# A change to a kernel

A Trainium2 kernel in raw Bass. Each change is traced through the code before it is run; then its result is given, and at the end why.

## The inputs

The reference program's inputs, by name, type and shape:

~~~text
L0_attn_x: float32 [32, 256, 128]
L0_attn_w_qkv: float32 [384, 128]
L0_attn_b_qkv: float32 [384]
L0_attn_w1_write: float32 [64, 128]
L0_attn_w2_write: float32 [64, 128]
L0_attn_w1_read: float32 [64, 128]
L0_attn_w2_read: float32 [64, 128]
L0_attn_w_out: float32 [128, 128]
L0_attn_b_out: float32 [128]
L0_attn_decay_logits: float32 [16]
L0_attn_bias_scale: float32 [16]
L0_ffn_Wg: float32 [128, 8]
L0_ffn_W1: float32 [8, 128, 256]
L0_ffn_W2: float32 [8, 128, 256]
L0_ffn_W3: float32 [8, 256, 128]
L0_c: float32 [32, 128]
L0_wmod: float32 [128, 768]
~~~

## The kernel

This version passes the check below. Parts that the changes do not touch are left out, as marked.

~~~python
import concourse.bass as bass
from concourse import mybir
from contextlib import ExitStack
fp32 = mybir.dt.float32
f32r = mybir.dt.float32r
bf16 = mybir.dt.bfloat16
i32 = mybir.dt.int32
u32 = mybir.dt.uint32
ALU = mybir.AluOpType
ACT = mybir.ActivationFunctionType
AX = mybir.AxisListType
P = 128
NB, T, D = 32, 256, 128
H, DH, PD = 16, 8, 4
NT = T // P
E, HF = 8, 256
NS, NM, NR = 6, 14, 6
# ... lines 18 to 20 left out
ROW = D + 2
TILES = 136
RING = 16
# ... lines 24 to 26 left out
RAW0 = NS * NM
TOP = NS * NV
# ... lines 29 to 33 left out
        self.sem, self.per = sem, per
def wait(eng, signal, batch, k=None):
    value = batch * signal.per + (signal.per if k is None else k)
    if not isinstance(value, int) or value > 0:
        eng.wait_ge(signal.sem, value)
# ... lines 39 to 77 left out
def build(nc, x, w_qkv, b_qkv, w1_write, w2_write, w1_read, w2_read, w_out, b_out,
          decay_logits, bias_scale, Wg, W1, W2, W3, c, wmod, out):
    with ExitStack() as whole:
# ... lines 81 to 83 left out
        def sem(name):
            held.append(nc.alloc_semaphore(name=name))
            return held[-1]
# ... lines 87 to 92 left out
        def signal(name, per=1):
            return Signal(sem(name), per)
# ... lines 95 to 98 left out
        tile_no = sb(whole, "tile_no", [1, TILES])
        pads = sb(whole, "pads", [P, 16, ROW])
        xg = nc.dram_tensor("xg", (XROWS, ROW), fp32).ap()
        yab = nc.dram_tensor("yab", (YROWS, D), fp32).ap()
        kq_rows = [nc.dram_tensor(f"kq_rows{n}", (2, TOP, H, T), bf16).ap() for n in range(2)]
        mod_rows = nc.dram_tensor("mod_rows", (NB, 3 * D), fp32).ap()
        mod = sb(whole, "mod", [P, 6, NB])
        ident = sb(whole, "ident", [P, P])
# ... lines 107 to 120 left out
        ebase = a("ebase", [P, E])
        trib = a("trib", [P, P], bf16)
# ... lines 123 to 128 stand in the diff
        attend(nc, whole, attention, sb, sem, signal, locals())
        attention.close()
        release(mark)
        experts(nc, whole, sb, sem, signal, locals())
def setup(nc, stack, sem, sb, v):
    x, mod, ident = v["x"], v["mod"], v["ident"]
    w_proj, decay = v["w_proj"], v["decay"]
    with stack:
# ... lines 137 to 150 left out
        e_i = s("e_i", [P, E], i32); eb_i = s("eb_i", [P, E], i32); ec_i = s("ec_i", [P, E], i32); no_i = s("no_i", [1, TILES], i32)
# ... lines 152 to 159 left out
        pool_step, ident_ok, cols_ok = (sem(n) for n in ("pool_step", "ident_ok", "cols_ok"))
# ... lines 161 to 165 left out
        with nc.Block() as block:
            @block.sync
            def _(sp):
                sp.dma_start(wq_raw[:], v["w_qkv"].rearrange("(m p) d -> p m d", p=P)).then_inc(ld_w, 16)
                for n, w in enumerate(("w1_write", "w1_read", "w2_write", "w2_read")):
                    sp.dma_start(wl_raw[:, n, :], v[w]).then_inc(ld_w, 16)
                sp.dma_start(wo_raw[:], v["w_out"]).then_inc(ld_w, 16)
                for n in range(8):
                    k = NB * NT // 8
                    sp.dma_start(v["x_all"][:, n * k * D:(n + 1) * k * D].rearrange("p (n d) -> p n d", d=D), xd[:, n * k:(n + 1) * k, :]).then_inc(ld_x, 16)
                sp.wait_ge(ld_x, 128)
            @block.gpsimd
            def _(pool):
                n = [0]
                def step(ins):
                    ins.then_inc(pool_step, 1)
                    n[0] += 1
                    pool.wait_ge(pool_step, n[0])
# ... lines 184 to 186 left out
                step(nc.gpsimd.iota(dist_i[:], pattern=[[1, P]], base=0, channel_multiplier=-1))
                nc.gpsimd.tensor_scalar(dist[:], dist_i[:], 0.0, None, ALU.max)
                step(nc.gpsimd.iota(steps_i[:, 0, :], pattern=[[-1, P]], base=P, channel_multiplier=0))
                step(nc.gpsimd.iota(steps_i[:, 1, :], pattern=[[1, P]], base=0, channel_multiplier=0))
                nc.gpsimd.tensor_copy(v["line_decay"][:], steps_i[0:6 * H]).then_inc(cols_ok, 1)
                step(nc.gpsimd.iota(e_i[:], pattern=[[1, E]], base=0, channel_multiplier=0))
# ... lines 193 to 198 left out
                nc.gpsimd.iota(no_i[:], pattern=[[1, TILES]], base=0, channel_multiplier=0)
                nc.gpsimd.memset(tri0[:], 1.0)
                step(nc.gpsimd.iota(ec_i[:], pattern=[[CAP, E]], base=0, channel_multiplier=1))
# ... lines 202 to 204 left out
                step(nc.gpsimd.affine_select(out=tri1[:], in_=tri0[:], compare_op=ALU.is_gt, fill=0.0, base=0,
                                             pattern=[[1, P]], channel_multiplier=-1))
                nc.gpsimd.tensor_copy(v["trib"][:], tri1[:])
                step(nc.gpsimd.memset(v["pads"][:], 0.0))
                step(nc.gpsimd.iota(v["pads"][:, :, D:D + 1].bitcast(i32), pattern=[[P, 16], [0, 1]], base=2 * NB * T,
                                    channel_multiplier=1))
                step(nc.gpsimd.memset(mask0[:], 0.0))
                step(nc.gpsimd.affine_select(out=mask1[:], in_=mask0[:], compare_op=ALU.is_ge, fill=MASK, base=0,
                                             pattern=[[-1, P]], channel_multiplier=1))
                nc.gpsimd.tensor_copy(v["causal"][:], mask1[:])
# ... lines 215 to 225 stand in the diff
                pool.wait_ge(setup_done, 1)
            @block.tensor
            def _(pe):
                pe.wait_ge(ident_ok, 1)
                pe.wait_ge(ld_c, 16 * 2)
                nc.tensor.transpose(tC[:, 256:256 + NB], c_raw[:], ident[0:NB, 0:NB]).then_inc(cT_ok, 1)
                pe.wait_ge(ld_w, 16 * 6)
                for m in range(3):
                    nc.tensor.transpose(tA[:, m * P:(m + 1) * P], wq_raw[:, m, :], ident[:])
                nc.tensor.transpose(tA[:, 3 * P:4 * P], wo_raw[:], ident[:])
                for n in range(4):
                    last = nc.tensor.transpose(tB[:, n * 64:(n + 1) * 64], wl_raw[:, n, :], ident[0:64, 0:64])
                last.then_inc(wT_ok, 1)
                pe.wait_ge(az_ok, 2)
                for n in range(2):
                    nc.tensor.matmul(tD[:, n:n + 1], bias_turned[:, n], ident[:, 0:1], start=True, stop=True)
                nc.tensor.matmul(tD[:, 2:3], bias_qkv[:, 2 * D:3 * D], ident[:, 0:1], start=True, stop=True)
                nc.tensor.matmul(tD[0:6 * H, 3:4], log_rep[:].rearrange("p c h -> p (c h)"), ident[:, 0:1],
# ... lines 244 to 252 left out
                for n, m in enumerate((3, 4, 5)):
# ... lines 254 to 256 left out
            def _(act):
                act.dma_start(c_raw[:], v["c"]).then_inc(ld_c, 16)
                act.dma_start(wmod_sb[:], v["wmod"]).then_inc(ld_c, 16)
                act.dma_start(logit[:], v["decay_logits"].rearrange("(a n) -> a n", a=1).broadcast_to([P, H])).then_inc(ld_d, 16)
                act.dma_start(bscale[:], v["bias_scale"].rearrange("(a n) -> a n", a=1).broadcast_to([P, H])).then_inc(ld_v, 16)
                act.dma_start(bias_qkv[:], v["b_qkv"].rearrange("(a n) -> a n", a=1).broadcast_to([P, 3 * D])).then_inc(ld_v, 16)
# ... lines 263 to 280 left out
            def _(dve):
                n = [0]
                def step(ins):
# ... lines 284 to 292 stand in the diff
                nc.vector.tensor_scalar(w_proj[:, P:2 * P].rearrange("p (d h) -> p d h", d=DH), by_dim(tA[:, 0:P]), SCALE, None, ALU.mult)
                nc.vector.tensor_copy(w_proj[:, 2 * P:3 * P], tA[:, 2 * P:3 * P])
# ... lines 295 to 300 left out
                nc.vector.tensor_copy(v["line_scale"][:, NT:2 * NT, :], bscale[:].unsqueeze(1).broadcast_to([P, NT, H]))
                dve.wait_ge(ln_ok, 1)
                step(nc.vector.scalar_tensor_tensor(out=lam[:], in0=lam2[:], scalar=0.0, in1=lz[:], op0=ALU.max, op1=ALU.add))
                step(nc.vector.tensor_scalar(ez[:], lam[:], -1.0, None, ALU.mult))
                for m in range(2):
                    nc.vector.tensor_copy(bias_turned[:, m].rearrange("p (d h) -> p d h", d=DH), by_dim(bias_qkv[:, (1 - m) * D:(2 - m) * D]))
                nc.vector.tensor_copy(log_rep[:], ez[:].unsqueeze(1).broadcast_to([P, 6, H])).then_inc(az_ok, 1)
# ... lines 308 to 311 left out
                nc.vector.tensor_scalar(v["bias_kq"][:, 1:2], tD[:, 1:2], SCALE, None, ALU.mult)
                nc.vector.tensor_copy(bias_v[:], tD[:, 2:3]).then_inc(columns_ok, 1)
                dve.wait_ge(out_bias_ok, 1)
                step(nc.vector.tensor_tensor(bias_out[:], tD[:, 4:5], bout[:], ALU.add))
                for h in range(H):
                    last = nc.vector.tensor_scalar(decay[:, h, :], dist[:], ez[:, h:h + 1], None, ALU.mult)
                last.then_inc(arg_ok, 1)
                dve.wait_ge(mod_ok, 1)
                step(nc.vector.tensor_copy(mod[:], tC[:, 0:6 * NB].rearrange("p (m b) -> p m b", b=NB)))
                for m in (1, 4):
                    nc.vector.tensor_scalar(mod[:, m, :], mod[:, m, :], 1.0, None, ALU.add)
                gates = mod[:, 2:6:3, :]
                nc.vector.tensor_scalar(ga_sign[:], gates, 0.0, 2.0, ALU.is_ge, ALU.mult)
                step(nc.vector.tensor_scalar(ga_two[:], gates, -1.0, None, ALU.mult))
                step(nc.vector.tensor_tensor(ga_abs[:], ga_two[:], gates, ALU.max))
                step(nc.vector.tensor_scalar(ga_two[:], ga_abs[:], 0.25, None, ALU.max))
                step(nc.vector.tensor_scalar(ga_abs[:], ga_sign[:], 1.0, None, ALU.subtract))
                nc.vector.tensor_tensor(gates, ga_abs[:], ga_two[:], ALU.mult).then_inc(gates_ok, 1)
                dve.wait_ge(gates_ok, 1)
                step(nc.vector.tensor_scalar(v["gate_bias"][:], mod[:, 2, :], bias_out[:], None, ALU.mult))
def attend(nc, whole, stack, sb, sem, signal, v):
    x_all, mod, ident = v["x_all"], v["mod"], v["ident"]
    run, onesb, trib, xg, kq_rows = v["run"], v["onesb"], v["trib"], v["xg"], v["kq_rows"]
    w_proj, w_outT, bias_kq, decay = v["w_proj"], v["w_outT"], v["bias_kq"], v["decay"]
    causal, identb = v["causal"], v["identb"]
# ... lines 337 to 346 stand in the diff
        line_part = a("line_part", [6 * H, 3, 3 * T], bf16)
        line_val = a("line_val", [6 * H, 3 * T])
# ... lines 349 to 385 left out
        ps = lambda name, shape: stack.enter_context(nc.psum_tensor(name, shape, fp32))
# ... lines 387 to 393 left out
        sp_settled, dve_settled, pool_settled, init = sem("sp_settled"), sem("dve_settled"), sem("pool_settled"), sem("init")
# ... lines 395 to 397 left out
        outered, crossed, squares, sums, clamped = (signal(n) for n in ("outered", "crossed", "squares", "sums", "clamped"))
# ... lines 399 to 428 left out
        with nc.Block() as block:
            @block.sync
            def _(sp):
                def hold(signal, batch, k=None):
                    wait(sp, signal, batch, k)
                    settle(sp, sp_settled)
                def mod_rows(jb, par):
                    hold(staged, jb - 2)
                    sp.dma_start(mod_row[par][:].rearrange("p m d -> p (m d)"),
                                 v["mod_rows"][one(jb), 0:2 * D].broadcast_to([P, 2 * D])).then_inc(mod_loaded[par].sem, 16)
                def slots(par, kq, rows):
                    if rows == "raw":
                        return kq_rows[par][kq, RAW0:TOP].rearrange("(s r) h t -> (r h) s t", s=NS)
                    main = kq_rows[par][kq, 0:RAW0].rearrange("(s r) h t -> r h s t", s=NS)
                    main = main[0:DH] if rows == "dims" else main[DH:NM]
                    return main.rearrange("r h s t -> (r h) s t")
                def spread(dst, parts, kq, done):
                    for s0, count, part in COMP_K if kq == 0 else COMP_Q:
                        src = parts[:, part:part + 1].broadcast_to([parts.shape[0], count, parts.shape[2]]) if kq == 0 else parts[:, 0:count]
                        sp.dma_start(dst[:, s0:s0 + count], src).then_inc(done, 16)
                def store_dims(jb, par):
                    hold(dim_low, jb)
                    for kq in range(2):
                        spread(slots(par, kq, "dims"), dim_part[:, :, kq], kq, dims_stored.sem)
                def store_lines(jb, par):
                    hold(line_low, jb)
                    for kq in range(2):
                        half = slice(kq * P, kq * P + P)
                        spread(slots(par, kq, "raw"), line_part[:, :, kq * T:(kq + 1) * T], kq, lines_stored.sem)
                        spread(slots(par, kq, "decayed")[:, :, half], line_part[:, :, 2 * T + kq * P:2 * T + (kq + 1) * P], kq, lines_stored.sem)
                def load_rows(jb, par, half):
                    heads = slice(8 * half, 8 * half + 8)
# ... lines 461 to 466 left out
                    sp.dma_start(KT[par][0:TOP, heads, :], kq_rows[par][0, :, heads, :]).then_inc(done, 16)
                    sp.dma_start(QF[par][0:RAW0, heads, :], kq_rows[par][1, 0:RAW0, heads, :]).then_inc(done, 16)
                    sp.dma_start(QI[par][RAW0:TOP, heads, :], kq_rows[par][1, RAW0:TOP, heads, :]).then_inc(done, 16)
                def load_peaks(jb, par, half):
                    hold(used[f"max{half}"], jb)
                    sp.dma_start(QF[par][TOP:TOP + 3, 8 * half:8 * half + 8, :], peakT[half][:]).then_inc(peak_loaded[half].sem, 16)
                def body(b, par):
# ... lines 474 to 483 left out
                        mod_rows(b - 1, 1 - par)
                    if live(b + 3):
# ... lines 486 to 492 stand in the diff
                def incidences(b, par, p):
                    wait(pe, weighed, b, p)
                    for n in range(2):
                        h = 2 * p + n
                        for t in range(NT):
                            blk = slice(t * P, (t + 1) * P)
                            last = nc.tensor.matmul(inc[:, n, t, :], KT[par][:, h, blk], QI[par][:, h, blk],
                                                    start=True, stop=True)
                    last.then_inc(inc_ready.sem, 1)
                def scores(b, par, p):
# ... lines 503 to 505 left out
                    for n in range(2):
                        h = 2 * p + n
                        nc.tensor.matmul(sc[:, n, 0:T], KT[par][:, h, 0:P], QF[par][:, h, :], start=True, stop=False)
                        nc.tensor.matmul(sc[:, n, T:3 * P], KT[par][:, h, P:T], QF[par][:, h, P:T], start=False, stop=False)
                        last = nc.tensor.matmul(diagonal(sc, n), causal[:], identb[:].unsqueeze(1).broadcast_to([P, 2, P]),
                                                start=False, stop=True)
                    last.then_inc(sc_ready.sem, 1)
                def prescores(b, par, p):
# ... lines 514 to 516 left out
                    for n in range(2):
                        h = 2 * p + n
                        nc.tensor.matmul(pre[:, n, 0:P], QF[par][0:TOP, h, 0:P], KT[par][0:TOP, h, 0:P], start=True, stop=False)
                        nc.tensor.matmul(pre[:, n, P:3 * P], QF[par][0:TOP, h, P:T], KT[par][0:TOP, h, :], start=False, stop=False)
# ... lines 521 to 537 left out
                def job(n, b, par):
# ... lines 539 to 596 left out
                    elif name == "rank":
# ... lines 598 to 602 left out
                        last = nc.tensor.matmul(B[:, 0:NT * E].rearrange("p (t e) -> p t e", t=NT), onesb[:],
                                                run[:].unsqueeze(1).broadcast_to([P, NT, E]), start=False, stop=True)
# ... lines 605 to 610 left out
                def body(b, par):
                    for p in range(8):
# ... lines 613 to 620 left out
                        small = [n for n, (slot, name, off, bk) in enumerate(JOBS) if slot == p]
# ... lines 622 to 629 left out
                            values_out(b, par, p - 1)
                        if p == 0 and live(b - 1):
# ... lines 632 to 638 stand in the diff
                def body(b, par):
                    for p in range(8):
                        if p == 0 and live(b) and not live(b - 1):
                            weigh(b, 0)
                        if live(b):
# ... lines 644 to 646 left out
                            nc.vector.tensor_tensor(diag, diag, tt[p % 2][:], ALU.add).then_inc(added.sem, 1)
# ... lines 648 to 661 left out
                def weigh(b, p):
                    wait(dve, inc_ready, b, p + 1)
                    wait(dve, added, b, p - 1)
                    nc.vector.tensor_tensor(
                        tt[p % 2][:], inc[:], decay[:, 2 * p:2 * p + 2, :].unsqueeze(2).broadcast_to([P, 2, NT, P]),
                        ALU.mult).then_inc(weighed.sem, 1)
                def split_peaks(jb, half):
# ... lines 669 to 673 left out
                    part = peak_part[half]
                    nc.vector.tensor_scalar(part[:, :, 0, :], peak_q[:], -1.0, None, ALU.mult).then_inc(peak_step.sem, 1)
                    wait(dve, peak_step, jb, 4 * half + 2)
                    nc.vector.scalar_tensor_tensor(out=peak_rest[:, 0], in0=peak_q[:], scalar=-1.0, in1=part[:, :, 0, :],
                                                   op0=ALU.mult, op1=ALU.subtract).then_inc(peak_step.sem, 1)
                    wait(dve, peak_step, jb, 4 * half + 3)
                    nc.vector.tensor_copy(part[:, :, 1, :], peak_rest[:, 0]).then_inc(peak_step.sem, 1)
                    wait(dve, peak_step, jb, 4 * half + 4)
                    nc.vector.tensor_tensor(part[:, :, 2, :], peak_rest[:, 0], part[:, :, 1, :], ALU.subtract).then_inc(peak_split.sem, 1)
# ... lines 683 to 693 left out
                def extras(b, par, p):
# ... lines 695 to 726 left out
                    if p == 3 and live(b - 3):
                        jb, mine = b - 3, stage[1 - par]
# ... lines 729 to 734 left out
                        nc.vector.tensor_tensor(run[:], run[:], hot_sum[:, 0, :], ALU.add).then_inc(route_step.sem, 1)
# ... lines 736 to 740 left out
                        nc.vector.tensor_tensor(run[:], run[:], hot_sum[:, 1, :], ALU.add).then_inc(run_added.sem, 1)
# ... lines 742 to 746 left out
                        nc.vector.tensor_scalar(eg1[:], egap[:], 1.0, None, ALU.add).then_inc(route_step.sem, 1)
# ... lines 748 to 751 left out
                        nc.vector.reciprocal(mine[:, :, 0, D + 1], eg1[:]).then_inc(route_step.sem, 1)
# ... lines 753 to 757 left out
                    if p == 6 and live(b - 1):
# ... lines 759 to 761 left out
                        nc.vector.tensor_tensor(xs, bank[BANK["res"]][:, 0:T], xs, ALU.add).then_inc(used["res"].sem, 1)
# ... lines 763 to 773 left out
                    if p == 4 and live(b + 3):
# ... lines 775 to 777 left out
                        nc.vector.reduce_sum(norm_sq[:], square[:].rearrange("p k c h -> p k h c"), AX.X).then_inc(sums.sem, 1)
                        wait(dve, sums, jb)
                        wait(dve, logged, jb - 1)
                        nc.vector.tensor_scalar(norm_half[:], norm_sq[:], 1e-24, -0.5, ALU.max, ALU.mult)
# ... lines 782 to 789 left out
                def heads_norm(jb, half):
# ... lines 791 to 793 left out
                    nc.vector.reciprocal(rden[:], B[:, :, :, DH]).then_inc(recip.sem, 1)
# ... lines 795 to 797 left out
                    nc.vector.tensor_tensor(
                        attn[:, :, 64 * half:64 * half + 64].rearrange("p t (q d) -> p t q d", d=DH), B[:, :, :, 0:DH],
# ... lines 800 to 816 stand in the diff
                def evacuate(name, jb, par):
                    B = bank[BANK[name]]
# ... lines 819 to 824 left out
                    elif name == "kq":
# ... lines 826 to 830 left out
                        wait(act, used["kq"], jb)
# ... lines 832 to 867 left out
                def body(b, par):
                    for p in range(8):
# ... lines 870 to 889 left out
                        if p == 4 and live(b + 3):
                            wait(act, crossed, b + 3)
                            wait(act, sums, b + 2)
# ... lines 893 to 898 left out
                            nc.scalar.activation(root[:], norm_ln[:], ACT.Exp, scale=-0.5).then_inc(rooted.sem, 1)
                        if p == 2 and live(b - 3):
# ... lines 901 to 907 stand in the diff
                def body(b, par):
                    for p in range(8):
# ... lines 910 to 936 left out
                def inverse_std(jb, var, mv, ve, stepped, rs, done, last_read):
                    wait(pool, var, jb)
                    settle(pool, pool_settled)
                    nc.gpsimd.tensor_scalar(ve[:], mv[:, :, 1], EPS, None, ALU.add).then_inc(stepped.sem, 1)
# ... lines 941 to 943 left out
                def normalise(jb, rstd, mv, rs, xhat, stepped, done, read):
                    each = [P, NT, D]
                    wait(pool, read, jb - 1)
                    nc.gpsimd.tensor_tensor(xhat[:], x_all[:, span(jb * T, T)].rearrange("p (t d) -> p t d", t=NT),
                                            mv[:, :, 0:1].broadcast_to(each), ALU.subtract).then_inc(stepped.sem, 1)
# ... lines 949 to 975 left out
                def crosses(jb):
# ... lines 977 to 994 left out
                    for r, (f0, f1) in enumerate(((11, 14), (13, 7), (6, 9))):
                        last = nc.gpsimd.tensor_tensor(cross_last[:, :, :, r, :], by_kind[:, :, :, f0, :], by_kind[:, :, :, f1, :], ALU.subtract)
                    last.then_inc(crossed.sem, 1)
                def line_values(jb):
                    wait(pool, rooted, jb)
                    a0, a1 = newton
                    nc.gpsimd.tensor_tensor(a0[:], root[:], root[:], ALU.mult).then_inc(newton_step.sem, 1)
                    wait(pool, newton_step, jb, 1)
                    nc.gpsimd.tensor_tensor(a1[:], a0[:], norm_half[:], ALU.mult).then_inc(newton_step.sem, 1)
                    wait(pool, newton_step, jb, 2)
                    nc.gpsimd.tensor_tensor(a0[:], a1[:], three_halves[:].unsqueeze(2).broadcast_to([P, KT2, H]), ALU.add)\
                      .then_inc(newton_step.sem, 1)
                    wait(pool, newton_step, jb, 3)
                    nc.gpsimd.tensor_tensor(a1[:], a0[:], root[:], ALU.mult).then_inc(newton_step.sem, 1)
                    wait(pool, newton_step, jb, 4)
                    nc.gpsimd.tensor_tensor(a0[:], a1[:], v["line_scale"][:], ALU.mult).then_inc(newton_step.sem, 1)
                    wait(pool, newton_step, jb, 5)
                    wait(pool, ready["lineT"], jb - 1)
                    nc.gpsimd.tensor_tensor(line_tok[:].rearrange("p (k t) r h -> p k t r h", k=2),
                                            cross_all.rearrange("p k t (r h) -> p k t r h", h=H),
                                            a0[:].rearrange("p (k t) h -> p k t h", k=2).unsqueeze(3).broadcast_to([P, 2, NT, 6, H]), ALU.mult)\
                      .then_inc(line_turn.sem, 1)
                def decayed(jb):
                    wait(pool, used["lineT"], jb)
                    nc.gpsimd.tensor_tensor(
# ... lines 1020 to 1026 stand in the diff
    H2 = 2 * HF
    x_all, run, onesb, pads, xg, yab = v["x_all"], v["run"], v["onesb"], v["pads"], v["xg"], v["yab"]
    ident = v["ident"]
    QN = NB * NT // 4
    with whole.enter_context(ExitStack()) as stack:
# ... lines 1032 to 1036 left out
        gate_row = a("gate_row", [P, NB, D])
# ... lines 1038 to 1040 left out
        is_past = a("is_past", [1, TILES, E])
        past_tiles = a("past_tiles", [1, TILES, E])
        expert_f = a("expert_f", [1, TILES])
        before_f = a("before_f", [1, TILES])
        tile_base = a("tile_base", [1, TILES])
        row_f = a("row_f", [1, TILES])
        expert_i = a("expert_i", [1, TILES + RING], i32)
        row_i = a("row_i", [1, TILES], i32)
        pad_at = a("pad_at", [P, E], i32)
        xt = [a(f"xt{n}", [P, ROW]) for n in range(RING)]
        x_hi = [a(f"x_hi{n}", [P, P], f32r) for n in range(2)]
        x_lo = [a(f"x_lo{n}", [P, P], f32r) for n in range(2)]
# ... lines 1053 to 1059 stand in the diff
        ps = lambda name, shape: stack.enter_context(nc.psum_tensor(name, shape, fp32))
        up = [ps(f"up{n}", [P, H2]) for n in range(2)]
        xT = [ps(f"xT{n}", [P, 512]) for n in range(2)]
# ... lines 1063 to 1069 left out
            sem(n) for n in ("sending", "counted", "table_step", "pads_known", "tables_known"))
        x_loaded = [signal(f"x_loaded{n}", 16) for n in range(RING)]
        x_turned, x_high, x_low = signal("x_turned", RING), signal("x_high", RING), signal("x_low", RING)
# ... lines 1073 to 1080 stand in the diff
        outd = v["out"].rearrange("b (t p) d -> p b t d", p=P)
        def tiles(engine, body):
            body(0, RING)
            with engine.Fori(1, LAST) as i:
                body(i, RING)
            body(LAST, TILES % RING)
        def known(engine, table, count, most):
            _, values = nc.values_load_multi_w_load_instructions(
                table[0:1, count], engines=[engine], min_val=0, max_val=most,
                skip_runtime_bounds_check_because="the table is worked out from counts on the chip and bounded there")
# ... lines 1091 to 1096 stand in the diff
                dma(xg[span(row, P), :], pads[:, e, :]).then_inc(done, 16)
        def tile_at(i, r):
            return i * RING + r
        def exists(i, r):
            return not isinstance(i, int) or 0 <= i * RING + r < TILES
        with nc.Block() as block:
            @block.sync
            def _(sp):
                for e in range(E):
                    for n, w in enumerate(("W1", "W2")):
                        sp.dma_start(w_raw[:, e, n, :], v[w][e]).then_inc(w_loaded[e // 2], 16)
                sp.dma_start(gate_row[:].rearrange("p b d -> p (b d)"),
                             v["mod_rows"][:, 2 * D:3 * D].unsqueeze(0).broadcast_to([P, NB, D])).then_inc(gates_loaded, 16)
                sp.wait_ge(pads_known, 1)
                pad(sp.dma_start, mybir.EngineType.SP, range(0, 4), padded[0])
                sp.wait_ge(padded[0], 16 * 4)
                sp.wait_ge(padded[1], 16 * 4)
                sp.wait_ge(spare_padded, 16)
                sp.wait_ge(tables_known, 2)
                def body(i, count):
# ... lines 1117 to 1129 stand in the diff
                    sp.dma_start(outd[:, 2 * c:2 * c + 2], ya[q][:, n].rearrange("p (b t) d -> p b t d", t=NT)).then_inc(stored, 16)
                sp.wait_ge(stored, 16 * 16)
            @block.tensor
            def _(pe):
                nc.tensor.matmul(y[0][:, 0:E], onesb[:], run[:], start=True, stop=True).then_inc(counted, 1)
                def turn_x(i, r):
                    wait(pe, x_loaded[r % RING], i + r // RING)
                    wait(pe, x_low, i, r - 1)
                    nc.tensor.transpose(xT[r % 2][:, 0:P], xt[r % RING][:, 0:D], ident[:]).then_inc(x_turned.sem, 1)
                def upward(i, r, e):
# ... lines 1140 to 1143 left out
                    out = up[r % 2][:]
# ... lines 1145 to 1148 left out
                def turn_h(i, r):
                    wait(pe, hidden, i, r + 1)
                    wait(pe, h_kept, i, r - 1)
                    for m in range(2):
                        last = nc.tensor.transpose(hT[r % 2][:, m * P:(m + 1) * P], hid[r % 2][:, m * P:(m + 1) * P], ident[:])
# ... lines 1154 to 1176 left out
                pe.wait_ge(tables_known, 1)
                pe.wait_ge(w3_loaded, 16)
# ... lines 1179 to 1184 stand in the diff
                act.dma_start(xg[E * CAP:XROWS, :].rearrange("(n p) d -> p n d", p=P), pads[:, 8:16, :]).then_inc(spare_padded, 16)
                act.wait_ge(pads_known, 1)
# ... lines 1187 to 1190 left out
                def x_first(i, r):
                    wait(act, x_turned, i, r + 1)
                    nc.scalar.activation(x_hi[r % 2][:], xT[r % 2][:, 0:P], ACT.Copy).then_inc(x_high.sem, 1)
                def body(i, count):
                    for r in range(count):
                        wait(act, up_ready, i, r + 1)
                        wait(act, hidden, i, r - 1)
                        nc.scalar.activation(silu[r % 2][:], up[r % 2][:, 0:HF], ACT.Silu).then_inc(silued.sem, 1)
# ... lines 1199 to 1205 left out
                    nc.scalar.activation(hidT[r % 2][:], hT[r % 2][:, 0:HF], ACT.Copy).then_inc(h_kept.sem, 1)
                x_first(0, 0)
# ... lines 1208 to 1217 stand in the diff
                def step(ins):
                    ins.then_inc(table_step, 1)
                    n[0] += 1
                    dve.wait_ge(table_step, n[0])
# ... lines 1222 to 1224 left out
                step(nc.vector.memset(expert_i[:], 0))
                dve.wait_ge(counted, 1)
                nc.vector.tensor_tensor(pad_at[:], y[0][:, 0:E], v["ecol"][:], ALU.add).then_inc(pads_known, 1)
                step(nc.vector.tensor_scalar(count_i[:], y[0][0:1, 0:E], float(P - 1), None, ALU.add))
                step(nc.vector.tensor_scalar(tiles_i[:], count_i[:], 7, None, ALU.logical_shift_right))
                step(nc.vector.tensor_copy(cum[0][:, 4:], tiles_i[:]))
                for k, by in enumerate((1, 2, 4)):
                    step(nc.vector.tensor_tensor(cum[k + 1][:, 4:], cum[k][:, 4:], cum[k][:, 4 - by:E + 4 - by], ALU.add))
                each = [1, TILES, E]
                step(nc.vector.tensor_tensor(is_past[:], v["tile_no"][:].unsqueeze(2).broadcast_to(each),
                                             cum[3][:, 4:].unsqueeze(1).broadcast_to(each), ALU.is_ge))
                nc.vector.reduce_sum(expert_f[:], is_past[:], AX.X)
                step(nc.vector.tensor_tensor(past_tiles[:], is_past[:], cum[0][:, 4:].unsqueeze(1).broadcast_to(each), ALU.mult))
                nc.vector.tensor_scalar(expert_i[:, 2:TILES + 2], expert_f[:], float(E - 1), None, ALU.min).then_inc(tables_known, 1)
                step(nc.vector.reduce_sum(before_f[:], past_tiles[:], AX.X))
                step(nc.vector.scalar_tensor_tensor(out=tile_base[:], in0=before_f[:], scalar=-1.0, in1=v["tile_no"][:],
                                                    op0=ALU.mult, op1=ALU.add))
                step(nc.vector.tensor_scalar(row_f[:], expert_f[:], float(CAP), None, ALU.mult))
                nc.vector.scalar_tensor_tensor(out=row_i[:], in0=tile_base[:], scalar=float(P), in1=row_f[:],
                                               op0=ALU.mult, op1=ALU.add).then_inc(tables_known, 1)
# ... lines 1245 to 1248 left out
                def x_rest(i, r):
                    wait(dve, x_high, i, r + 1)
                    nc.vector.tensor_tensor(x_lo[r % 2][:], xT[r % 2][:, 0:P], x_hi[r % 2][:].bitcast(fp32),
# ... lines 1252 to 1262 stand in the diff
                        wait(dve, silued, i, r + 1)
                        wait(dve, h_turned, i, r - 1)
                        nc.vector.tensor_tensor(hid[r % 2][:], silu[r % 2][:], up[r % 2][:, HF:H2], ALU.mult).then_inc(hidden.sem, 1)
# ... lines 1266 to 1272 left out
                scale_y(LAST, TILES % RING - 2)
                scale_y(LAST, TILES % RING - 1)
# ... lines 1275 to 1299 stand in the diff
                    for r in range(count):
# ... lines 1301 to 1307 stand in the diff
def kernel(**inputs):
    import numpy as _np
# ... lines 1310 to 1321 left out
~~~

## The check

Each version is built for the chip and then run in the instruction-level simulator with its race detector on. The run must end, and the outputs must be finite and agree with the reference within bounds. A version can fail by a data race, a semaphore race, a deadlock, NaN or inf, wrong values, a read of memory that it has not written, or a refusal by the build. The simulator fills memory that was never written with NaN and refuses most reads of bytes that still belong to an earlier tile.

## Change 1, to the kernel above

~~~diff
--- before.py
+++ after.py
@@ -123,6 +123,10 @@
         ids = a("ids", [P, NB, NT, 2], i32)
         modr = a("modr", [NB, 3, D])
         neg_half = a("neg_half", [P, NT])
+        KT = [a(f"KT{n}", [P, H, T], bf16) for n in range(2)]
+        QF = [a(f"QF{n}", [P, H, T], bf16) for n in range(2)]
+        QI = [a(f"QI{n}", [P, H, T], bf16) for n in range(2)]
+        VP = [a(f"VP{n}", [P, NT, H, 32]) for n in range(2)]
         mark = len(held)
         setup(nc, ExitStack(), sem, sb, locals())
         release(mark)
@@ -215,11 +219,17 @@
                 nc.gpsimd.wait_ge(ident_ok, 1)
                 step(nc.gpsimd.tensor_copy(v["identb"][:], ident[:]))
                 step(nc.gpsimd.memset(zero_rows[:], 0.0))
-                for n in range(2):
+                for par in range(2):
                     for kq, half in ((0, 1), (1, 0)):
-                        main = v["kq_rows"][n][kq, 0:RAW0].rearrange("(s r) h t -> r h s t", s=NS)[DH:NM]
+                        main = v["kq_rows"][par][kq, 0:RAW0].rearrange("(s r) h t -> r h s t", s=NS)[DH:NM]
                         pool.dma_start(main.rearrange("r h s t -> (r h) s t")[:, :, half * P:half * P + P],
                                        zero_rows[0:6 * H].unsqueeze(1).broadcast_to([6 * H, NS, P])).then_inc(v["zeros_stored"], 16)
+                ones_pair = 0x3F803F80
+                step(nc.gpsimd.memset(v["QI"][1][:].rearrange("p h t -> p (h t)").bitcast(u32), 0))
+                for m in range(2):
+                    step(nc.gpsimd.memset(v["KT"][m][96:P].rearrange("p h t -> p (h t)").bitcast(u32), ones_pair))
+                    step(nc.gpsimd.memset(v["VP"][m][:], 0.0))
+                    step(nc.gpsimd.memset(v["VP"][m][:, :, :, DH:DH + 1], 1.0))
                 pool.wait_ge(exp_ok, 1)
                 nc.gpsimd.affine_select(out=decay[:], in_=decay[:], compare_op=ALU.is_gt, fill=0.0, base=0,
                                         pattern=[[0, H], [1, P]], channel_multiplier=-1).then_inc(setup_done, 1)
@@ -284,9 +294,12 @@
                     ins.then_inc(dve_step, 1)
                     n[0] += 1
                     dve.wait_ge(dve_step, n[0])
+                for par in range(2):
+                    nc.vector.memset(v["QF"][par][:].rearrange("p h t -> p (h t)").bitcast(u32), 0)
                 dve.wait_ge(ld_d, 16)
                 step(nc.vector.tensor_scalar(lam2[:], logit[:], -1.0, None, ALU.mult))
                 nc.vector.tensor_tensor(az[:], logit[:], lam2[:], ALU.max).then_inc(az_ok, 1)
+                nc.vector.memset(v["QI"][0][:].rearrange("p h t -> p (h t)").bitcast(u32), 0)
                 dve.wait_ge(wT_ok, 1)
                 by_dim = lambda t: t.rearrange("p (h d) -> p d h", d=DH)
                 nc.vector.tensor_copy(w_proj[:, 0:P].rearrange("p (d h) -> p d h", d=DH), by_dim(tA[:, P:2 * P]))
@@ -337,10 +350,7 @@
     KT2 = 2 * NT
     with stack.enter_context(ExitStack()):
         a = lambda name, shape, dt=fp32: sb(stack, name, shape, dt)
-        KT = [a(f"KT{n}", [P, H, T], bf16) for n in range(2)]
-        QF = [a(f"QF{n}", [P, H, T], bf16) for n in range(2)]
-        QI = [a(f"QI{n}", [P, H, T], bf16) for n in range(2)]
-        VP = [a(f"VP{n}", [P, NT, H, 32]) for n in range(2)]
+        KT, QF, QI, VP = v["KT"], v["QF"], v["QI"], v["VP"]
         dim_part = a("dim_part", [P, 3, 2, T], bf16)
         dim_val = a("dim_val", [P, 2, T])
         dim_rest = a("dim_rest", [P, 2, T])
@@ -486,7 +496,7 @@
                         store_dims(b + 3, 1 - par)
                 sp.wait_ge(v["mod_stored"], 16)
                 sp.wait_ge(v["zeros_stored"], 16 * 4)
-                sp.wait_ge(init, 2)
+                sp.wait_ge(init, 1)
                 iterations(sp, body)
             @block.tensor
             def _(pe):
@@ -632,7 +642,7 @@
                             values_out(b - 1, 1 - par, 7)
                         for n in small[2:]:
                             job(n, b, par)
-                pe.wait_ge(init, 2)
+                pe.wait_ge(init, 1)
                 iterations(pe, body)
             @block.vector
             def _(dve):
@@ -800,17 +810,8 @@
                         rden[:].unsqueeze(3).broadcast_to([P, NT, 8, DH]), ALU.mult).then_inc(used[f"head{half}"].sem, 1)
                 nc.vector.memset(three_halves[:], 1.5)
                 for n in range(2):
-                    nc.vector.memset(QF[n][:], 0.0)
-                    nc.vector.memset(QI[n][:], 0.0)
-                    nc.vector.memset(KT[n][96:P], 1.0)
-                    nc.vector.memset(VP[n][:], 0.0)
                     last = nc.vector.memset(hT[n][:, 0:1], 0.0)
                 last.then_inc(init, 1)
-                dve.wait_ge(init, 1)
-                for n in range(2):
-                    last = nc.vector.memset(VP[n][:, :, :, DH:DH + 1], 1.0)
-                last.then_inc(init, 1)
-                dve.wait_ge(init, 2)
                 iterations(dve, body)
             @block.scalar
             def _(act):
@@ -901,7 +902,7 @@
                             wait(act, gapped, b - 3)
                             wait(act, probs, b - 4)
                             nc.scalar.activation(egap[:], gap[:], ACT.Exp).then_inc(gap_exp.sem, 1)
-                act.wait_ge(init, 2)
+                act.wait_ge(init, 1)
                 iterations(act, body)
             @block.gpsimd
             def _(pool):
@@ -1020,7 +1021,7 @@
                         line_val[:, 2 * T:3 * T].rearrange("p (n k) -> p n k", n=2),
                         line_val[:, 0:2 * T].rearrange("p (n k) -> p n k", n=4)[:, 0:4:3, :],
                         v["line_decay"][:], ALU.mult).then_inc(line_decayed.sem, 1)
-                pool.wait_ge(init, 2)
+                pool.wait_ge(init, 1)
                 iterations(pool, body)
                 wait(pool, scattered, NB - 1)
 def experts(nc, whole, sb, sem, signal, v):
@@ -1053,7 +1054,7 @@
         silu = [a(f"silu{n}", [P, HF]) for n in range(2)]
         hid = [a(f"hid{n}", [P, HF]) for n in range(2)]
         hidT = [a(f"hidT{n}", [P, HF]) for n in range(2)]
-        y_out = [a(f"y_out{n}", [P, D]) for n in range(4)]
+        y_out = [a(f"y_out{n}", [P, D]) for n in range(8)]
         ya = [a(f"ya{n}", [P, QN, D]) for n in range(4)]
         yb = [a(f"yb{n}", [P, QN, D]) for n in range(3)]
         yb.append(w_raw[:].rearrange("p e n h -> p (e n h)")[:, 0:QN * D].rearrange("p (n d) -> p n d", d=D))
@@ -1073,8 +1074,9 @@
         up_ready, silued, hidden = signal("up_ready", RING), signal("silued", RING), signal("hidden", RING)
         h_turned, h_kept = signal("h_turned", RING), signal("h_kept", RING)
         y_ready, y_scaled = signal("y_ready", RING), signal("y_scaled", RING)
-        y_sent = [signal(f"y_sent{n}", 4 * RING) for n in range(4)]
-        y_loaded = [sem(f"y_loaded{n}") for n in range(4)]
+        y_sent = [signal(f"y_sent{n}", 2 * RING) for n in range(8)]
+        y_loaded = [sem(f"y_loaded{n}") for n in range(8)]
+        sums = up + xT
         paired, gated, summed, stored = signal("paired"), signal("gated"), signal("summed"), sem("stored")
         LAST = TILES // RING
         yab_rows = yab[0:2 * NB * T, :].rearrange("(k p n) d -> k p n d", k=2, p=P)
@@ -1091,6 +1093,8 @@
             return values
         def quarter(c):
             return c // 4, slice(4 * (c % 4), 4 * (c % 4) + 4)
+        def eighth(o):
+            return slice(o % 2 * QN // 2, (o % 2 + 1) * QN // 2)
         def pad(dma, engine, group, done):
             rows = known(engine, pad_at, slice(group[0], group[-1] + 1), E * CAP - P)
             for e, row in zip(group, rows):
@@ -1117,13 +1121,13 @@
                     rows = known(mybir.EngineType.SP, row_i, span(tile_at(i, 0), count), XROWS - P)
                     for r, row in enumerate(rows):
                         if not (isinstance(i, int) and i == 0):
-                            wait(sp, y_sent[r % 4], i - 1, 16 * (r // 4 + 1))
+                            wait(sp, y_sent[r % 8], i - 1, 16 * (r // 8 + 1))
                         sp.dma_start(xt[r][:], xg[span(row, P), :]).then_inc(x_loaded[r].sem, 16)
                 tiles(sp, body)
-                for n in range(4):
-                    sp.wait_ge(y_sent[n].sem, 16 * (TILES // 4))
-                for q in range(4):
-                    sp.dma_start(ya[q][:], yab_rows[0, :, q * QN:(q + 1) * QN]).then_inc(y_loaded[q], 16)
+                for n in range(8):
+                    sp.wait_ge(y_sent[n].sem, 16 * (TILES // 8))
+                for o in range(8):
+                    sp.dma_start(ya[o // 2][:, eighth(o)], yab_rows[0, :, o * QN // 2:(o + 1) * QN // 2]).then_inc(y_loaded[o], 16)
                 for c in range(16):
                     q, n = quarter(c)
                     wait(sp, summed, c)
@@ -1179,6 +1183,16 @@
                 turn_x(0, 0)
                 turn_x(0, 1)
                 tiles(pe, body)
+                for c in range(16):
+                    q, n = quarter(c)
+                    if c % 2 == 0:
+                        pe.wait_ge(y_loaded[c // 2], 32)
+                    if c >= 4:
+                        wait(pe, gated, c - 4)
+                    for k, part in enumerate((ya, yb)):
+                        last = nc.tensor.matmul(sums[c % 4][:], ident[:], part[q][:, n].rearrange("p n d -> p (n d)"),
+                                                start=(k == 0), stop=(k == 1))
+                    last.then_inc(paired.sem, 1)
             @block.scalar
             def _(act):
                 act.dma_start(w3[:], v["W3"].rearrange("e (m p) d -> p e m d", p=P)).then_inc(w3_loaded, 16)
@@ -1208,10 +1222,10 @@
                 x_first(0, 1)
                 tiles(act, body)
                 keep_h(LAST, TILES % RING - 1)
-                for n in range(4):
-                    act.wait_ge(y_sent[n].sem, 16 * (TILES // 4))
-                for q in range(4):
-                    act.dma_start(yb[q][:], yab_rows[1, :, q * QN:(q + 1) * QN]).then_inc(y_loaded[q], 16)
+                for n in range(8):
+                    act.wait_ge(y_sent[n].sem, 16 * (TILES // 8))
+                for o in range(8):
+                    act.dma_start(yb[o // 2][:, eighth(o)], yab_rows[1, :, o * QN // 2:(o + 1) * QN // 2]).then_inc(y_loaded[o], 16)
             @block.vector
             def _(dve):
                 n = [0]
@@ -1252,11 +1266,11 @@
                                             ALU.subtract).then_inc(x_low.sem, 1)
                 def scale_y(i, r):
                     wait(dve, y_ready, i, r + 1)
-                    if r >= 4:
-                        wait(dve, y_sent[r % 4], i, 16 * (r // 4))
+                    if r >= 8:
+                        wait(dve, y_sent[r % 8], i, 16 * (r // 8))
                     elif not (isinstance(i, int) and i == 0):
-                        wait(dve, y_sent[r % 4], i - 1, 4 * RING + 16 * (r // 4))
-                    nc.vector.tensor_scalar(y_out[r % 4][:], y[r % 2][:, 0:D], xt[r % RING][:, D + 1:D + 2], None, ALU.mult)\
+                        wait(dve, y_sent[r % 8], i - 1, 2 * RING + 16 * (r // 8))
+                    nc.vector.tensor_scalar(y_out[r % 8][:], y[r % 2][:, 0:D], xt[r % RING][:, D + 1:D + 2], None, ALU.mult)\
                       .then_inc(y_scaled.sem, 1)
                 def body(i, count):
                     for r in range(count):
@@ -1275,25 +1289,21 @@
                 dve.wait_ge(gates_loaded, 16)
                 def gate(c):
                     q, n = quarter(c)
-                    mine = ya[q][:, n].rearrange("p (b t) d -> p b t d", t=NT)
                     wait(dve, paired, c)
-                    nc.vector.tensor_tensor(mine, mine, gate_row[:, 2 * c:2 * c + 2].unsqueeze(2).broadcast_to([P, 2, NT, D]),
+                    nc.vector.tensor_tensor(ya[q][:, n].rearrange("p (b t) d -> p b t d", t=NT),
+                                            sums[c % 4][:].rearrange("p (b t d) -> p b t d", t=NT, d=D),
+                                            gate_row[:, 2 * c:2 * c + 2].unsqueeze(2).broadcast_to([P, 2, NT, D]),
                                             ALU.mult).then_inc(gated.sem, 1)
                 def add_x(c):
                     q, n = quarter(c)
                     wait(dve, gated, c)
                     nc.vector.tensor_tensor(ya[q][:, n], ya[q][:, n], x_all[:, c * 512:(c + 1) * 512].rearrange("p (n d) -> p n d", d=D),
                                             ALU.add).then_inc(summed.sem, 1)
-                for c in range(18):
-                    if c < 16:
-                        q, n = quarter(c)
-                        if c % 4 == 0:
-                            dve.wait_ge(y_loaded[q], 32)
-                        nc.vector.tensor_tensor(ya[q][:, n], ya[q][:, n], yb[q][:, n], ALU.add).then_inc(paired.sem, 1)
-                    if 0 <= c - 1 < 16:
-                        gate(c - 1)
-                    if 0 <= c - 2:
-                        add_x(c - 2)
+                for c in range(16):
+                    gate(c)
+                    if c > 0:
+                        add_x(c - 1)
+                add_x(15)
             @block.gpsimd
             def _(pool):
                 def body(i, count):
@@ -1301,7 +1311,7 @@
                         wait(pool, y_scaled, i, r + 1)
                         settle(pool, sending)
                         nc.gpsimd.indirect_dma_start(yab, bass.IndirectOffsetOnAxis(xt[r][:, D:D + 1].bitcast(i32), 0),
-                                                     y_out[r % 4][:], None).then_inc(y_sent[r % 4].sem, 16)
+                                                     y_out[r % 8][:], None).then_inc(y_sent[r % 8].sem, 16)
                 tiles(pool, body)
 _INS = ["x", "w_qkv", "b_qkv", "w1_write", "w2_write", "w1_read", "w2_read", "w_out", "b_out", "decay_logits", "bias_scale"]
 _INS = ["L0_attn_" + n for n in _INS] + ["L0_ffn_Wg", "L0_ffn_W1", "L0_ffn_W2", "L0_ffn_W3", "L0_c", "L0_wmod"]
~~~

### Trace

1. The hunks in order.
   - Build: KT, QF, QI, VP are now allocated before `setup`.
   - Setup gpsimd: loop name `n` becomes `par`; memsets of QI[1], KT[m][96:P], VP are added.
   - Setup vector: memsets of QF[0..1] and QI[0] as u32.
   - Attend: the allocations become lookups in `v`; the vector memsets and one `init` increment go; sync, tensor, scalar and gpsimd wait for `init` 1 instead of 2.
   - Experts: `y_out` 4 to 8, `y_sent` 4 to 8 with per 32, `y_loaded` 4 to 8, `sums = up + xT`, `eighth`.
   - Sync, scalar: new waits, eight half-quarter loads each.
   - Tensor: a 16-trip pair-sum epilogue. Vector: `gate` reads PSUM. Gpsimd: index `r % 8`.

2. Does renaming the loop matter? The gpsimd `step` does `n[0] += 1` on `n = [0]`. A later `step` after `for n in range(2)` would have found an integer. The new loops use `par` and `m`, and the vector loop uses `par`, so `n` stays the list.

3. Are the fills the same bytes? `ones_pair = 0x3F803F80` is two bf16 1.0 halves. If the constant passes through fp32, its set bits span 29 down to 7, 23 bits, so it is exact. Each row holds 16*256 = 4096 bf16, an even 2048 words. Zeros are trivially right. VP is zeroed inside a `step`, which waits, and then column DH gets 1.0 inside another `step`; the overlap is ordered. Partition start 96 lies on a quadrant. Gpsimd writes only SBUF here.

4. Are all the rows still covered? QF both by vector, QI[0] by vector, QI[1] by gpsimd, KT and VP both by the `m` loop. The old set was the same: QF, QI, KT[96:P], VP, VP ones.

5. Do these writes finish before attention reads? Gpsimd waits each `step`, then `setup_done`. The vector memsets carry no increment, but later vector instructions with waited `step`s follow them; the Trainium skill's PSUM page describes that engine's queue as strict FIFO. Across engines, the block boundary carries the order of setup results such as `w_proj[:, 2 * P:3 * P]` into attend. The vector stream ends with a waited `step`, after both memsets.

6. Does anything lose a wait with `init`? The one remaining increment sits on the last `hT` memset, after `three_halves`; FIFO covers the earlier memset. Sync, tensor, scalar and gpsimd wait for 1, which is reachable. Vector loses `dve.wait_ge(init, 1)` and `dve.wait_ge(init, 2)`; the first guarded its own VP writes, now in setup. Gpsimd reads `three_halves` after `init` 1. No printed vector line reads `hT` or `three_halves`.

7. Does the early allocation overrun? KT 16 KiB, QF 16, QI 16, VP 8: 56 KiB live beside setup's buffers, which are freed before attend's. The attention total does not change. The setup total cannot be formed from the printed lines, but the named setup tiles are a few KiB each at most. In experts, `y_out` grows by 4*512 = 2 KiB; its total cannot be formed because the weight tiles are left out, so a small space risk stays. Eight more semaphores come on top of an unseen base count.

8. The `y_sent` counts. Each batch has 16 tiles, two per semaphore, 32 = `2 * RING`. `scale_y` at i=0, r=8 waits y_sent[0] >= 16, the send of tile 0. At i=1, r=0 it waits 0*32+32 = 32: tiles 0 and 8 sent. At i=3, r=9: 96+16 = 112, seven sends, tiles up to (3,1). If the left-out body passes r=-2: index 6, r//8 = -1, value 32i-16, which is tile (i-1, 6) sent, as tile (i-1, 14) needs. Each buffer's next send follows the wait on its previous one, so only one send per semaphore is in flight.

9. Sync reuse of xt[r]: (i-1)*32 + 16*(r//8+1). For i=1, r=15: 32, tile 15 sent. For i=8, r=7: 224+16 = 240, fifteen sends, tile (7,7). At the end 136/8 = 17 sends, 272; LAST=8 has 8 tiles, one per semaphore, 8*2+1 = 17. Reached exactly.

10. Half loads: QN = 16, so `eighth(o)` is 0:8 or 8:16, and DRAM columns are 8o to 8o+8. Chunk c=0 uses q=0, 0:4, o=0; c=7 uses q=1, 12:16, o=3 covering 8:16; c=15 uses q=3, 12:16, o=7. Each `y_loaded[o]` gets 16 from sync and 16 from scalar; the wait for 32 needs both in full. That meets the skill's DMA warning about shared semaphores.

11. Does the epilogue collide with the last tiles in `up` or `xT`? Tensor's last `turn_h` needs `hidden`, so vector's read of `up` and, through `silued`, scalar's read are done. Besides, `y_loaded` follows every `y_sent`, which follows `y_scaled`, downstream of the xT readers. No reader remains. yb[3] over `w_raw` is loaded after all sends, as before.

12. Each `sums` tile is [P,512] fp32, 2 KiB, one bank. start on k=0 clears it and k=1 accumulates, stop last; identity fp32 against fp32. Four separate banks mean that no two groups share bits. For c=4 tensor waits gated 1, vector's read of sums[0]; for c=15 gated 12, chunk 11 in sums[3]. Vector and tensor thus never share a bank.

13. Does the ring deadlock? Vector runs gate(0), which needs paired 1, then gate(1), add_x(0), and so on to gate(15), add_x(14), add_x(15). `gate(c)` needs only `paired` c+1, tensor needs `gated` c-3; no cycle. `gate` writes ya after tensor's read through `paired`; add_x waits `gated` c+1; sync waits `summed`. One PSUM input per vector instruction is legal.

14. No fault is found. The riskiest new access is tensor's write into the retired `up` and `xT` banks, closed by `pe.wait_ge(y_loaded[c // 2], 32)` and `wait(pe, gated, c - 4)`. Residual risk is the unseen SBUF total. The forecast is a pass.

Verdict before the run: it passes the check (chance of passing: 86 in 100).

### Result

The version passed the check. It also gave the right result on a Trainium2 chip.

## Why change 1 passed

A near version failed with a data race:

~~~text
RaceCondition: Serialization hazard (Pool instruction with Q7 core 6 writing SBUF partitions 96-111 then Pool instruction with Q7 core 0 writing SBUF partitions 96-111): the earlier instruction is Pool instruction #42 and engine Pool is only synchronized with Pool instructions through #41 when the current instruction issues; two Q7 cores both reading, or both writing, the same 16 SBUF partitions at the same time can corrupt data and hang the Pool engine (seen on trn2 hardware). Make the Pool engine wait for the earlier instruction's completion before it issues the current one.
Earlier instruction:
[cut]
~~~

From that version to this one:

~~~diff
--- before.py
+++ after.py
@@ -230,5 +230,5 @@
                     step(nc.gpsimd.memset(v["KT"][m][96:P].rearrange("p h t -> p (h t)").bitcast(u32), ones_pair))
                     step(nc.gpsimd.memset(v["VP"][m][:], 0.0))
-                    nc.gpsimd.memset(v["VP"][m][:, :, :, DH:DH + 1], 1.0)
+                    step(nc.gpsimd.memset(v["VP"][m][:, :, :, DH:DH + 1], 1.0))
                 pool.wait_ge(exp_ok, 1)
                 nc.gpsimd.affine_select(out=decay[:], in_=decay[:], compare_op=ALU.is_gt, fill=0.0, base=0,
~~~

The rule comes from the message: two Q7 cores writing the same 16 SBUF partitions at once is a hazard, and the Pool engine must wait for the earlier instruction. The GPSIMD page supports it, since consecutive Pool instructions are no barrier between cores.

Cores are counted from an operand's start partition. `v["KT"][m][96:P]` starts at 96, so core 0 writes 96-111. A VP memset starts at 0, so core 6 writes those partitions.

The loop alternates the two maps. After the VP[0] ones memset comes the KT[1] memset, which matches the message's "core 6 writing SBUF partitions 96-111 then ... core 0". The near version differs only in leaving that ones memset outside `step`. The pair is therefore likely VP[0] ones as #42, then KT[1]; the message's text for the earlier instruction is cut. The buffers differ; the shared partitions are enough.

Here `step(nc.gpsimd.memset(v["VP"][m][:, :, :, DH:DH + 1], 1.0))` waits on `pool_step` before the next KT memset. The steps on the QI[1] and KT memsets cover the other crossings. After VP[1], the step is not needed against `decay[:]` on this rule if that tile also starts at 0. In the kernel before the change these fills were `nc.vector.memset` lines, so no Pool cores were involved.

The trace in hindsight. The deciding lines fall to step 3, which saw that the zero memset sits "inside a `step`, which waits" and the ones memset "inside another `step`", but used it only for the zero-then-one overlap in VP. It noted "Partition start 96 lies on a quadrant" without the shift of cores, so the crossing from VP[0] to KT[1] was never tested. Step 14 put the riskiest access in the PSUM banks; the near run places a real risk in the Pool fills.

The counts in steps 8 to 13 hold on recount. Step 7's "a few KiB each at most" rested on left-out allocations, and step 8's r=-2 case on a left-out body; the pass settles that the build finds space.

To carry over. When fills move to the Pool engine, compare start partitions of neighbouring Pool instructions that both read or both write: where they differ and the ranges overlap, the same partitions belong to different Q7 cores, so a wait or an explicit drain must stand between them even for different buffers.
